# A change to a kernel

A Trainium2 kernel in raw Bass. Each change is traced through the code before it is run; then its result is given, and at the end why.

## The inputs

From the reference program:

~~~python
kernel_name = 'mk_decoder_preln_d1_seqx_r4_80c261'
~~~

The reference program's inputs, by name, type and shape:

~~~text
x: float32 [16, 256, 512]
ctx_2048: float32 [16, 256, 512]
L0_attn_w_qkv: float32 [512, 1536]
L0_attn_w_out: float32 [512, 512]
L0_attn_decay_param: float32 [16]
L0_xattn_encoding: float32 [2, 1, 1, 512, 16]
L0_xattn_Wq: float32 [256, 256]
L0_xattn_bq: float32 [256]
L0_xattn_Wk: float32 [256, 256]
L0_xattn_bk: float32 [256]
L0_xattn_Wv: float32 [256, 256]
L0_xattn_bv: float32 [256]
L0_xattn_Wm: float32 [256, 256]
L0_xattn_bm: float32 [256]
L0_ffn_router_w: float32 [8, 512]
L0_ffn_w1: float32 [8, 704, 512]
L0_ffn_w2: float32 [8, 512, 352]
~~~

## The kernel

This version passes the check below. Parts that the changes do not touch are left out, as marked.

~~~python
import concourse.bass as bass
from concourse import mybir
from contextlib import ExitStack
FP32 = mybir.dt.float32
FP32R = mybir.dt.float32r
BF16 = mybir.dt.bfloat16
I32 = mybir.dt.int32
U32 = mybir.dt.uint32
ALU = mybir.AluOpType
ACT = mybir.ActivationFunctionType
AX = mybir.AxisListType
P = 128
B, T, HID = 16, 256, 512
TT = T // P
HC = HID // P
H = 16
LN_EPS = 1e-05
DEN_EPS = 1e-06
class Count:
    def __init__(self, engine, sem):
        self.engine, self.sem, self.base, self.n = engine, sem, 0, 0
    def inc(self, instruction):
        instruction.then_inc(self.sem, 1)
        self.n += 1
        return self.base + self.n
    def wait(self, value):
        self.engine.wait_ge(self.sem, value)
    def link(self, instruction):
        self.wait(self.inc(instruction))
# ... lines 30 to 39 left out
def build_stage_a(nc, x, w_qkv, w_out, decay_rows, ident_in, head_sum_in, head_spread_in, x1, xn1):
    with ExitStack() as ctx:
        def sb(name, shape, dt=FP32):
            return ctx.enter_context(nc.sbuf_tensor("a_" + name, shape, dt))
        def pb(name, shape=(P, 512), dt=FP32):
            return ctx.enter_context(nc.psum_tensor("a_" + name, list(shape), dt))
        def sem(name):
            return ctx.enter_context(nc.semaphore("a_" + name))
# ... lines 48 to 117 left out
        W_LO_BY_POOL = (HC - 1,)
# ... lines 119 to 130 left out
            def _(sp):
                sp.dma_start(x_in[:], x[0].rearrange("(t p) n -> p t n", p=P)).then_inc(x_loaded, 16)
                sp.dma_start(ident[:], ident_in).then_inc(consts_in, 16)
                sp.dma_start(decay_p[:], decay_rows).then_inc(consts_in, 16)
                for k in range(HC):
                    sp.dma_start(weights[:, k, 0:3 * HID], w_qkv[k * P:(k + 1) * P, :]).then_inc(w_in[k], 16)
                    sp.dma_start(weights[:, k, 3 * HID:], w_out[k * P:(k + 1) * P, :]).then_inc(w_in[k], 16)
                sp.dma_start(head_sum[:], head_sum_in).then_inc(consts_in, 16)
                sp.dma_start(head_spread[:], head_spread_in).then_inc(consts_in, 16)
                def body(b, par, prev, nxt):
                    if nxt:
                        sp.wait_ge(x_free, b + 2)
                        sp.dma_start(x_in[:], x[bass.ds(b + 1, 1)].rearrange("a (t p) n -> p (a t) n", p=P)) \
                          .then_inc(x_loaded, 16)
                    if prev:
                        sp.wait_ge(res_free, b)
                        sp.dma_start(x_res[:], x[bass.ds(b - 1, 1)].rearrange("a (t p) n -> p (a t) n", p=P)) \
                          .then_inc(res_loaded, 16)
                        sp.wait_ge(x1_ready, b)
                        sp.dma_start(x1[bass.ds(b - 1, 1)].rearrange("a (t p) n -> p (a t) n", p=P), x1_sb[:]) \
                          .then_inc(stored, 16)
                        sp.wait_ge(xn1_ready, b)
                        sp.dma_start(xn1[bass.ds(b - 1, 1)].rearrange("a (t p) n -> p (a t) n", p=P), xn1_sb[:]) \
                          .then_inc(stored, 16)
                per_iteration(sp, body)
                sp.wait_ge(stored, 32 * B + 32)
            @block.gpsimd
            def _(pool):
                pool.memset(half[:], -0.5).then_inc(rstd_ready, 1)
                pool.wait_ge(rstd_ready, 1)
                def rstd_of(b):
                    pool.wait_ge(var_ready, b + 1)
                    pool.tensor_tensor(rstd[:], var_eps[:], half[:], ALU.pow).then_inc(rstd_ready, 1)
                def body(b, par, prev, nxt):
                    if nxt:
                        rstd_of(b + 1)
                    if prev:
                        pool.wait_ge(var1_ready, b)
                        pool.tensor_tensor(rstd1[:], var_eps1[:], half[:], ALU.pow).then_inc(rstd1_ready, 1)
                rstd_of(0)
                for k in W_LO_BY_POOL:
                    split_weights(pool, k)
                per_iteration(pool, body)
# ... lines 174 to 239 left out
            def _(act):
                act.wait_ge(consts_in, 64)
                act.activation(decay_1[:], decay_p[:], ACT.Exp, scale=-1.0).then_inc(exp_ready, 1)
                def keep_xT(b, par):
                    for t in range(TT):
                        act.wait_ge(xt_full, 2 * b + t + 1)
                        act.copy(xT_hi[:, par, :, t * P:(t + 1) * P],
                                 ps_t[t][:].rearrange("p (c q) -> p c q", c=HC)).then_inc(xt_rounded, 1)
                def round_o(b, par):
                    for g in range(2):
                        act.wait_ge(w_free, 5 * b + 3 + g)
                        act.copy(o_hi[:, 2 * g:2 * g + 2, :], q_kv[:, par, 2 * g:2 * g + 2, :]).then_inc(o_rounded, 1)
                def body(b, par, prev, nxt):
                    for c in range(HC):
                        if nxt is not None:
                            act.wait_ge(qk_full, 4 * b + c + 1)
                            act.activation(e_qk[:, c % 2], ps_qk[c % 2][:].rearrange("p (r t) -> p r t", r=2), ACT.Exp) \
                               .then_inc(exp_ready, 1)
                        if prev and c == 1:
                            round_o(b - 1, 1 - par)
                        if nxt and c == 2:
                            keep_xT(b + 1, 1 - par)
                for k in range(HC):
                    if k == 1:
                        keep_xT(0, 0)
                    act.wait_ge(w_in[k], 32)
                    act.copy(w_hi[:, k, :], weights[:, k, :]).then_inc(w_rounded, 1)
                per_iteration(act, body)
# ... lines 268 to 378 left out
                    last = chain.inc(dve.tensor_scalar(decay[:, c, :], decay[:, c, :], decay_1[:, c:c + 1], None, ALU.mult))
                chain.wait(last)
                turn = 4 * 4 + 2 * 3
                body(0, 0, False, True)
                before = chain.n
                with dve.Fori(0, (B - 2) // 2) as i:
                    chain.base = i * (2 * turn)
                    assert body(i * 2 + 1, 1, True, True) == turn
                    assert body(i * 2 + 2, 0, True, True) == turn
                chain.base = 0
                chain.n = before + (B - 2) * turn
                body(B - 1, 1, True, False)
                body(B, 0, True, None)
HD = 16
N = HID
NJ = N // P
VH = 2 * HD + 1
RING = 4
LAG = 2
Q_PARTS = (0, 1, 2, 0, 1, 0)
K_PARTS = (0, 0, 0, 1, 1, 2)
ROWS = len(Q_PARTS) * HD
MAX_ROWS = 3
def build_stage_b(nc, x1, xn1, ctx_in, wq, wk, wv, wm, bq_rows, bk_rows, bv_rows, bm_cols, enc, router_t, ident_in,
                  x2, xn2, logits):
    with ExitStack() as ctx:
        def sb(name, shape, dt=FP32):
            return ctx.enter_context(nc.sbuf_tensor("b_" + name, shape, dt))
        def pb(name, shape=(P, 512), dt=FP32):
            return ctx.enter_context(nc.psum_tensor("b_" + name, list(shape), dt))
        def sem(name):
            return ctx.enter_context(nc.semaphore("b_" + name))
        def dram(name, shape, dt=FP32):
            return nc.dram_tensor("b_" + name, shape, dt, kind="Internal").ap()
        MH = H // 2 * NJ
        w_q, w_k, w_v, w_m = (sb(n, [P, TT, T]) for n in ("w_q", "w_k", "w_v", "w_m"))
        bias_qk = sb("bias_qk", [P, 2 * T])
        bias_v = sb("bias_v", [P, T])
        bias_m = sb("bias_m", [P, TT])
        cos_f = sb("cos_f", [P, NJ, HD])
        sin_f = sb("sin_f", [P, NJ, HD])
        w_router = sb("w_router", [P, HC, 8])
        ident = sb("ident", [P, P])
        half = sb("half", [P, TT])
        xn = sb("xn", [P, TT, HID])
        ctx_sb = sb("ctx_sb", [P, TT, HID])
        stats2 = sb("stats2", [P, TT, 6])
        mean_var2 = sb("mean_var2", [P, TT, 2])
        var_eps2 = sb("var_eps2", [P, TT])
        rstd2 = sb("rstd2", [P, TT])
        qk_b = sb("qk_b", [P, 2 * T])
        rot = sb("rot", [P, 2, 2 * T])
        qk_rot = sb("qk_rot", [P, NJ, 2 * T])
        parts = sb("parts", [P, 4, 3, N], BF16)
        q_stack = sb("q_stack", [ROWS + MAX_ROWS, 2, H, N], BF16)
        k_stack = sb("k_stack", [ROWS + MAX_ROWS, 2, H, N], BF16)
        v_sb = sb("v_sb", [P, 2, NJ, H, VH], FP32R)
        v_full = qk_b[:].rearrange("p (j h d) -> p j h d", j=2, d=HD)
        row_max = sb("row_max", [P, 2, P])
        neg_rest = sb("neg_rest", [MH, P])
        neg_parts = sb("neg_parts", [MH, MAX_ROWS, P], BF16)
        probs = sb("probs", [P, RING, 2, N])
        probs_hi = sb("probs_hi", [P, RING, 2, N], FP32R)
        probs_lo = sb("probs_lo", [P, RING, 2, N], FP32R)
        o_sb = sb("o_sb", [VH, 2, 4, N])
        sums = sb("sums", [P, H * N // P])
        rsums = sb("rsums", [P, H * N // P])
        o_cat = sb("o_cat", [P, TT, N])
        x2_sb = sb("x2_sb", [P, TT, HID])
        r_cat = x2_sb
        xn2_sb = sb("xn2_sb", [P, TT, HID])
        x_res = xn2_sb
        xn2_T = rot[:].rearrange("p t (c q) -> p t c q", c=HC)
        parts_dram = dram("parts_dram", (2, 2, 3, P, N), BF16)
        neg_dram = dram("neg_dram", (MAX_ROWS, H * N), BF16)
        o_dram = dram("o_dram", (H, HD, N))
        o_lo_dram = dram("o_lo_dram", (H, HD, N))
        sum_dram = dram("sum_dram", (H, N))
        rsum_dram = dram("rsum_dram", (H, N))
        rsum16_dram = dram("rsum16_dram", (H, HD, N))
        ps_s = [pb(f"ps_s{i}", (P, 2 * N)) for i in range(2)]
        ps_o = [pb(f"ps_o{i}") for i in range(2)]
        ps_w = [pb(f"ps_w{i}") for i in range(2)]
        consts_in = sem("consts_in")
        xn_loaded, ctx_loaded, res_loaded = sem("xn_loaded"), sem("ctx_loaded"), sem("res_loaded")
        inputs_free = sem("inputs_free")
        half_ready = sem("half_ready")
        var2_ready, rstd2_ready = sem("var2_ready"), sem("rstd2_ready")
        w_full = sem("w_full")
        w_free = sem("w_free")
        rot_ready = sem("rot_ready")
        parts_ready = sem("parts_ready")
        parts_stored = [sem(f"parts_stored{i}") for i in range(2)]
        stacks_in = [sem(f"stacks_in{i}") for i in range(2)]
        v_ready = sem("v_ready")
        max_ready = sem("max_ready")
        neg_ready, neg_stored = sem("neg_ready"), sem("neg_stored")
        neg_in = [sem(f"neg_in{i}") for i in range(2)]
        s_full = sem("s_full")
        e_ready = sem("e_ready")
        hi_ready = sem("hi_ready")
        lo_ready = sem("lo_ready")
        pv_done = sem("pv_done")
        o_kept = sem("o_kept")
        o_stored = [sem(f"o_stored{i}") for i in range(2)]
        o_loaded, o_added, sums_loaded = sem("o_loaded"), sem("o_added"), sem("sums_loaded")
        rsums_ready, rsums_moved, r_loaded = sem("rsums_ready"), sem("rsums_moved"), sem("r_loaded")
        o_ready = sem("o_ready")
        o_used = sem("o_used")
        x2_ready, xn2_ready = sem("x2_ready"), sem("xn2_ready")
        x2_stored = sem("x2_stored")
        xn2T_ready = sem("xn2T_ready")
        s_dve = sem("dve")
        passed, pool_passed = sem("passed"), sem("pool_passed")
        def maxima_of(first, end):
            return tuple(("max", k) for k in range(first, end))
        STEPS = {
            0: (("qk", 0),) + maxima_of(32, 36), 1: maxima_of(36, 42), 2: (("qk", 1),) + maxima_of(42, 46),
            3: maxima_of(46, 52), 4: (("qk", 2),) + maxima_of(52, 57), 5: maxima_of(57, 64),
            6: (("neg", 1), ("qk", 3)), 7: (("split", 0), ("merge", 0), ("merge", 1)),
            8: (("split", 1), ("v", 0)), 9: (("norm2", 0), ("split", 2), ("split", 3)),
            10: (("v", 1), ("turn2", 0), ("turn2", 1)) + maxima_of(0, 4), 11: maxima_of(4, 11),
            12: (("route", 0),) + maxima_of(11, 17), 13: maxima_of(17, 24), 14: maxima_of(24, 32), 15: (("neg", 0),),
        }
        HALF = H // 2 * NJ
        FOR_NEXT = 4 + 4 + 2 + HALF + 1
        FOR_OWN = HALF + 1
        FOR_PREVIOUS = 2 + 2 + 1
        def offset_of(name, k):
            if name in ("merge", "norm2", "turn2", "route"):
                return -1
            return 0 if (name, k) == ("neg", 1) or (name == "max" and k >= HALF) else 1
        def steps_beside(h, prev, own, nxt):
            wanted = {-1: prev, 0: own, 1: nxt}
            return [(name, k, offset_of(name, k)) for name, k in STEPS[h] if wanted[offset_of(name, k)]]
        def head_before(b, par, h):
            return (b, par, h - LAG) if h >= LAG else (b - 1, 1 - par, h - LAG + H)
        def interleaved(main, beside):
            order, done = [], 0
            for n, item in enumerate(main):
                order.append(item)
                upto = (n + 1) * len(beside) // len(main)
                order += beside[done:upto]
                done = upto
            return order + beside[done:]
        def batches(engine, body, count=None, turn=0):
            body(0, 0, False, True)
            before = count.n if count else 0
            with engine.Fori(0, (B - 2) // 2) as i:
                for k in range(2):
                    if count:
                        count.base = i * (2 * turn)
                    body(i * 2 + 1 + k, 1 - k, True, True)
                    if count:
                        assert count.n - before == (k + 1) * turn, (count.n - before, turn)
            if count:
                count.base, count.n = 0, before + (B - 2) * turn
            body(B - 1, 1, True, False)
            body(B, 0, True, None)
        def rows(ap, b):
            return ap[bass.ds(b, 1)].rearrange("a (t p) n -> p (a t) n", p=P)
        with nc.Block() as block:
            @block.sync
            def _(sp):
                def wait(s, value):
                    sp.wait_ge(s, value)
                    sp.sem_inc(passed, 1)
                def load_inputs(b):
                    if not isinstance(b, int) or b >= 1:
                        wait(inputs_free, b)
                    sp.dma_start(xn[:], rows(xn1, b)).then_inc(xn_loaded, 16)
                    sp.dma_start(ctx_sb[:], rows(ctx_in, b)).then_inc(ctx_loaded, 16)
                def parts_out(b, half, side):
                    n = 2 * half + side
                    wait(parts_ready, 4 * b + n + 1)
                    sp.dma_start(parts_dram[side, half].rearrange("s p n -> p s n"),
                                 parts[:, n]).then_inc(parts_stored[side], 16)
                def restack(b, par, half, side):
                    wait(parts_stored[side], 32 * b + 16 * half + 16)
                    heads = slice(half * H // 2, (half + 1) * H // 2)
                    stack, order = ((q_stack, Q_PARTS), (k_stack, K_PARTS))[side]
                    for first, end in ((0, 3), (3, 5), (5, 6)):
                        part = order[first]
# ... lines 562 to 566 left out
                            src = channels[part:part + 1].to_broadcast([n, HD, H // 2 * N])
                        sp.dma_start(stack[first * HD:end * HD, par, heads, :].rearrange("q h n -> q (h n)"), src) \
                          .then_inc(stacks_in[half], 16)
                def max_rows(b, par, half):
                    heads = slice(half * H // 2, (half + 1) * H // 2)
                    wait(neg_ready, 2 * b + half + 1)
                    sp.dma_start(neg_dram[:, half * MH * P:(half + 1) * MH * P].rearrange("s (r n) -> r s n", n=P),
                                 neg_parts[:]).then_inc(neg_stored, 16)
                    wait(neg_stored, 32 * b + 16 * half + 16)
                    sp.dma_start(q_stack[ROWS:ROWS + MAX_ROWS, par, heads, :],
                                 neg_dram.rearrange("s (h n) -> s h n", h=H)[:, heads]).then_inc(neg_in[half], 16)
                def outputs_in(b):
                    wait(o_stored[0], 96 * b + 96 + 48)
                    wait(o_stored[1], 96 * b + 96 + 48)
                    wait(o_used, b + 1)
                    sp.dma_start(sums[:], sum_dram.rearrange("h (q n) -> (h q) n", n=H * N // P)).then_inc(sums_loaded, 16)
                    sp.dma_start(o_cat[:], o_dram.rearrange("(t h) d n -> (h d) t n", t=TT)).then_inc(o_loaded, 16)
                    if not isinstance(b, int) or b >= 1:
                        wait(xn2T_ready, 2 * b)
                        wait(x2_stored, 32 * b + 32)
                    sp.dma_start(x_res[:], rows(x1, b)).then_inc(res_loaded, 16)
                def rsums_out(b):
                    if not isinstance(b, int) or b >= 1:
                        wait(r_loaded, 16 * b)
                    wait(rsums_ready, b + 1)
                    sp.dma_start(rsum_dram.rearrange("h (q n) -> (h q) n", n=H * N // P), rsums[:]).then_inc(rsums_moved, 16)
                def rsums_spread(b):
                    wait(rsums_moved, 32 * b + 16)
                    sp.dma_start(rsum16_dram, rsum_dram.unsqueeze(1).to_broadcast([H, HD, N])).then_inc(rsums_moved, 16)
                def rsums_in(b):
                    wait(rsums_moved, 32 * b + 32)
                    sp.dma_start(r_cat[:], rsum16_dram.rearrange("(t h) d n -> (h d) t n", t=TT)).then_inc(r_loaded, 16)
                def results_out(b):
                    wait(x2_ready, b + 1)
                    sp.dma_start(rows(x2, b), x2_sb[:]).then_inc(x2_stored, 16)
                    wait(xn2_ready, b + 1)
                    sp.dma_start(rows(xn2, b), xn2_sb[:]).then_inc(x2_stored, 16)
                load_inputs(0)
                for tile, src in ((w_q, wq), (w_k, wk), (w_v, wv), (w_m, wm)):
                    sp.dma_start(tile[:], src.rearrange("(c p) n -> p c n", p=P)).then_inc(consts_in, 16)
                for tile, src in ((bias_qk[:, 0:T], bq_rows), (bias_qk[:, T:2 * T], bk_rows), (bias_v[:], bv_rows)):
                    sp.dma_start(tile, src.to_broadcast([P, T])).then_inc(consts_in, 16)
                sp.dma_start(cos_f[:], enc[0].rearrange("(j p) d -> p j d", p=P)).then_inc(consts_in, 16)
                sp.dma_start(sin_f[:], enc[1].rearrange("(j p) d -> p j d", p=P)).then_inc(consts_in, 16)
                sp.dma_start(w_router[:], router_t.rearrange("(c p) e -> p c e", p=P)).then_inc(consts_in, 16)
                sp.dma_start(ident[:], ident_in).then_inc(consts_in, 16)
                sp.dma_start(bias_m[:], bm_cols).then_inc(consts_in, 16)
                for half in range(2):
                    for side in range(2):
                        parts_out(0, half, side)
                    for side in range(2):
                        restack(0, 0, half, side)
                def body(b, par, has_results, prev, nxt):
                    if nxt:
                        load_inputs(b + 1)
                    if has_results:
                        results_out(b - 2)
                    if nxt is not None:
                        max_rows(b, par, 0)
                    if prev:
                        outputs_in(b - 1)
                        rsums_out(b - 1)
                        rsums_spread(b - 1)
                        rsums_in(b - 1)
                    if nxt is not None:
                        max_rows(b, par, 1)
                    if nxt:
                        if prev:
                            wait(s_full, b * (2 * H))
                        for half in range(2):
                            for side in range(2):
                                parts_out(b + 1, half, side)
                            for side in range(2):
                                restack(b + 1, 1 - par, half, side)
                body(0, 0, False, False, True)
                body(1, 1, False, True, True)
                with sp.Fori(0, (B - 4) // 2) as i:
                    body(i * 2 + 2, 0, True, True, True)
                    body(i * 2 + 3, 1, True, True, True)
                body(B - 2, 0, True, True, True)
                body(B - 1, 1, True, True, False)
                body(B, 0, True, True, None)
                results_out(B - 1)
                wait(x2_stored, 32 * B + 32)
            @block.gpsimd
            def _(pool):
                pool.memset(half[:], -0.5).then_inc(half_ready, 1)
                pool.wait_ge(half_ready, 1)
                def wait(s, value):
                    pool.wait_ge(s, value)
                    pool.sem_inc(pool_passed, 1)
                def remainder(b, h, m):
                    pair = 2 * h + m
                    pool.wait_ge(hi_ready, 2 * H * b + pair + 1)
                    at = pair % RING
                    pool.tensor_tensor(probs_lo[:, at], probs[:, at], probs_hi[:, at], ALU.subtract).then_inc(lo_ready, 1)
                def body(b, par, prev, nxt):
                    for h in range(H):
                        if nxt is not None:
                            for m in range(2):
                                remainder(b, h, m)
                        if h == 3 and prev:
                            wait(o_loaded, 16 * b)
                            pool.dma_start(o_cat[:], o_lo_dram.rearrange("(t h) d n -> (h d) t n", t=TT), accum_op=ALU.add) \
                                .then_inc(o_added, 16)
                        if h == 5 and prev:
                            pool.wait_ge(o_added, 16 * b)
                            pool.wait_ge(r_loaded, 16 * b)
                            pool.tensor_tensor(o_cat[:], o_cat[:], r_cat[:], ALU.mult).then_inc(o_ready, 1)
                        if h == 7 and prev:
                            pool.wait_ge(var2_ready, b)
                            pool.tensor_tensor(rstd2[:], var_eps2[:], half[:], ALU.pow).then_inc(rstd2_ready, 1)
                batches(pool, body)
            @block.scalar
            def _(act):
                for s in o_stored:
                    act.sem_inc(s, 48)
                act.sem_inc(e_ready, 2)
                act.sem_inc(o_kept, 2)
                def exps(b, par, h, m):
                    pair = 2 * h + m
                    act.wait_ge(s_full, 2 * H * b + pair + 1)
                    act.wait_ge(pv_done, 2 * H * b + pair + 1)
                    act.activation(probs[:, pair % RING], ps_s[m][:].rearrange("p (m n) -> p m n", m=2),
                                   ACT.Exp, scale=HD ** -0.5).then_inc(e_ready, 1)
                def rounded(b, h, m):
                    pair = 2 * h + m
                    act.wait_ge(e_ready, 2 * H * b + pair + 3)
                    act.copy(probs_hi[:, pair % RING], probs[:, pair % RING]).then_inc(hi_ready, 1)
                def keep(b, h, first):
                    g = h // 4
                    stored = o_stored[g % 2]
                    if h % 4 == 0:
                        act.wait_ge(stored, 96 * b + 48 * (g // 2) + 48)
                    act.wait_ge(pv_done, 2 * H * b + 2 * h + 2 + RING)
                    act.copy(o_sb[:, g % 2, h % 4, :], ps_o[h % 2][0:VH, :]).then_inc(o_kept, 1)
                    if h % 4 == 3:
                        if g == 0 and not first:
                            act.wait_ge(o_added, 16 * b)
                            act.wait_ge(sums_loaded, 16 * b)
                        act.wait_ge(o_kept, H * b + h + 3)
                        heads = slice(4 * g, 4 * g + 4)
                        act.dma_start(o_dram[heads].rearrange("h d n -> d h n"), o_sb[0:HD, g % 2]).then_inc(stored, 16)
                        act.dma_start(sum_dram[heads].unsqueeze(0), o_sb[HD:HD + 1, g % 2]).then_inc(stored, 16)
                        act.dma_start(o_lo_dram[heads].rearrange("h d n -> d h n"), o_sb[HD + 1:VH, g % 2]).then_inc(stored, 16)
                def body(b, par, prev, nxt):
                    for h in range(H):
                        if nxt is not None:
                            for m in range(2):
                                exps(b, par, h, m)
                                rounded(b, h, m)
                        if (prev if h < LAG else nxt is not None):
                            before, _, head = head_before(b, par, h)
                            keep(before, head, not prev)
                batches(act, body)
            @block.tensor
            def _(pe):
                uses = Count(pe, w_full)
                def bank():
                    pe.wait_ge(w_free, uses.base + uses.n + 1)
                    return ps_w[uses.n % 2]
                def project_qk(b, j):
                    w = bank()
                    for side, (src, weight) in enumerate(((xn, w_q), (ctx_sb, w_k))):
                        for c in range(TT):
                            last = pe.matmul(w[:, side * T:(side + 1) * T], src[:, c, j * P:(j + 1) * P], weight[:, c, :],
                                             start=(c == 0), stop=(c == TT - 1))
                    uses.inc(last)
                def project_v(b, i):
                    w = bank()
                    for k in range(2):
                        j = 2 * i + k
                        for c in range(TT):
                            last = pe.matmul(w[:, k * T:(k + 1) * T], ctx_sb[:, c, j * P:(j + 1) * P], w_v[:, c, :],
                                             start=(c == 0), stop=(c == TT - 1))
                    uses.inc(last)
# ... lines 743 to 751 left out
                def maxima(b, par, h, j):
                    if h % (H // 2) == 0 and j == 0:
                        pe.wait_ge(stacks_in[h // (H // 2)], 96 * b + 96)
                    w = bank()
                    uses.inc(pe.matmul(w[:], q_stack[0:ROWS, par, h, j * P:(j + 1) * P], k_stack[0:ROWS, par, h, :],
                                       start=True, stop=True))
                def transpose_max(b, half):
                    pe.wait_ge(max_ready, 2 * b + half + 1)
                    w = bank()
                    uses.inc(pe.transpose(w[:, 0:P], row_max[:, half, :], ident[:]))
                def scores(b, par, h, j):
                    m = j // 2
                    if h % (H // 2) == 0 and j == 0:
                        pe.wait_ge(neg_in[h // (H // 2)], 16 * b + 16)
                    if h == 0 and j == 0:
                        pe.wait_ge(v_ready, 2 * b + 2)
                    if j % 2 == 0:
                        pe.wait_ge(e_ready, 2 * H * b + 2 * h + m + 1)
                    last = pe.matmul(ps_s[m][:, (j % 2) * N:(j % 2 + 1) * N], k_stack[:, par, h, j * P:(j + 1) * P],
                                     q_stack[:, par, h, :], start=True, stop=True)
                    if j % 2:
                        last.then_inc(s_full, 1)
                def probs_v(b, par, h, j):
                    m, k = j // 2, j % 2
                    pair = 2 * h + m
                    if j == 0:
                        pe.wait_ge(o_kept, H * b + h + 1)
                    if k == 0:
                        pe.wait_ge(lo_ready, 2 * H * b + pair + 1)
                    v = v_sb[:, par, j, h, :]
                    pe.matmul(ps_o[h % 2][0:VH, :], v, probs_hi[:, pair % RING, k, :], start=(j == 0), stop=False)
                    last = pe.matmul(ps_o[h % 2][0:VH, :], v, probs_lo[:, pair % RING, k, :], start=False, stop=(j == NJ - 1))
                    if k:
                        last.then_inc(pv_done, 1)
                def merge(b, t):
                    if t == 0:
                        pe.wait_ge(o_ready, b + 1)
                    w = bank()
                    for c in range(TT):
                        last = pe.matmul(w[:], w_m[:, c, t * P:(t + 1) * P], o_cat[:, c, :], start=(c == 0), stop=(c == TT - 1))
                    uses.inc(last)
                def transpose_xn2(b, t):
                    if t == 0:
                        pe.wait_ge(xn2_ready, b + 1)
                    w = bank()
                    for c in range(HC):
                        last = pe.transpose(w[:, c * P:(c + 1) * P], xn2_sb[:, t, c * P:(c + 1) * P], ident[:])
                    uses.inc(last)
                def route(b):
                    pe.wait_ge(xn2T_ready, 2 * b + 2)
                    w = bank()
                    for t in range(TT):
                        for c in range(HC):
                            last = pe.matmul(w[:, t * 8:(t + 1) * 8], xn2_T[:, t, c, :], w_router[:, c, :],
                                             start=(c == 0), stop=(c == HC - 1))
                    uses.inc(last)
                def step(name, k, b, par):
                    if name == "qk":
                        if k == 0:
                            pe.wait_ge(xn_loaded, 16 * b + 16)
                            pe.wait_ge(ctx_loaded, 16 * b + 16)
                        project_qk(b, k)
                    elif name == "split":
                        transpose_qk(b, k)
                    elif name == "v":
                        project_v(b, k)
                    elif name == "max":
                        maxima(b, par, k // NJ, k % NJ)
                    elif name == "neg":
                        transpose_max(b, k)
                    elif name == "merge":
                        merge(b, k)
                    elif name == "turn2":
                        transpose_xn2(b, k)
                    elif name == "route":
                        route(b)
                def body(b, par, prev, nxt):
                    for h in range(H):
                        main = []
                        for m in range(2):
                            if (prev if h < LAG else nxt is not None):
                                main += [("probs_v", 2 * m, 0), ("probs_v", 2 * m + 1, 0)]
                            if nxt is not None:
                                main += [("scores", 2 * m, 0), ("scores", 2 * m + 1, 0)]
                        for name, k, off in interleaved(main, steps_beside(h, prev, nxt is not None, nxt)):
                            if name == "scores":
                                scores(b, par, h, k)
                            elif name == "probs_v":
                                probs_v(*head_before(b, par, h), k)
                            else:
                                step(name, k, b + off, (par + off) % 2)
                pe.wait_ge(consts_in, 16 * 12)
                for h in range(H):
                    for name, k, _ in steps_beside(h, False, False, True):
                        step(name, k, 0, 0)
                batches(pe, body, uses, FOR_NEXT + FOR_OWN + FOR_PREVIOUS)
            @block.vector
            def _(dve):
                chain = Count(dve, s_dve)
                taken = Count(dve, w_free)
                def bank():
                    dve.wait_ge(w_full, taken.base + taken.n + 1)
                    return ps_w[taken.n % 2]
                def pairs_of(ap):
                    return ap.rearrange("p (g k r h) -> p g k r h", g=4, r=2, h=H // 2)
                def rotate(b, j):
                    w = bank()
                    mark = taken.inc(dve.tensor_tensor(qk_b[:], w[:], bias_qk[:], ALU.add))
                    taken.wait(mark + 2)
                    dve.tensor_tensor(rot[:, 0].rearrange("p (g d h) -> p g d h", g=4, d=HD),
                                      qk_b[:].rearrange("p (g d h) -> p g d h", g=4, d=HD),
                                      cos_f[:, j, :].unsqueeze(1).unsqueeze(3).to_broadcast([P, 4, HD, H // 2]), ALU.mult)
                    t, o = pairs_of(qk_b[:]), pairs_of(rot[:, 1])
                    sin = sin_f[:, j, :].rearrange("p (k r) -> p k r", r=2)
                    for r in range(2):
                        last = dve.tensor_tensor(o[:, :, :, r], t[:, :, :, 1 - r],
                                                 sin[:, :, r].unsqueeze(1).unsqueeze(3).to_broadcast([P, 4, HD // 2, H // 2]),
                                                 ALU.mult)
                    chain.link(last)
                    dve.tensor_tensor(qk_rot[:, j, :], rot[:, 0], rot[:, 1], ALU.add).then_inc(rot_ready, 1)
                def split(b, t):
                    w = bank()
                    if t == 0 and (not isinstance(b, int) or b >= 1):
                        for side in range(2):
                            dve.wait_ge(parts_stored[side], 32 * b)
                    p = parts[:, t]
                    chain.link(dve.tensor_copy(p[:, 0, :], w[:]))
                    mark = taken.inc(dve.tensor_tensor(qk_b[:], w[:], p[:, 0, :], ALU.subtract))
                    taken.wait(mark + 2)
                    chain.link(dve.tensor_copy(p[:, 1, :], qk_b[:]))
                    dve.tensor_tensor(p[:, 2, :], qk_b[:], p[:, 1, :], ALU.subtract).then_inc(parts_ready, 1)
                    dve.wait_ge(parts_ready, 4 * b + t + 1)
                def keep_v(b, par, i):
                    w = bank()
                    mark = taken.inc(dve.tensor_tensor(
                        v_full, w[:].rearrange("p (j h d) -> p j h d", j=2, d=HD),
                        bias_v[:].rearrange("p (h d) -> p h d", d=HD).unsqueeze(1).to_broadcast([P, 2, H, HD]), ALU.add))
                    taken.wait(mark + 2)
                    v = v_sb[:, par, 2 * i:2 * i + 2]
                    chain.link(dve.tensor_copy(v[:, :, :, 0:HD], v_full))
                    chain.link(dve.tensor_tensor(v[:, :, :, HD + 1:VH], v_full, v[:, :, :, 0:HD], ALU.subtract))
                    dve.sem_inc(v_ready, 1)
                    if i == 1:
                        dve.sem_inc(inputs_free, 1)
                def reduce_max(b, h, j):
                    w = bank()
                    at = h % (H // 2) * NJ + j
                    mark = taken.inc(dve.tensor_reduce(row_max[:, h // (H // 2), at:at + 1], w[:], AX.X, ALU.max))
                    if h % (H // 2) == H // 2 - 1 and j == NJ - 1:
                        taken.wait(mark + 2)
                        dve.sem_inc(max_ready, 1)
                def negate_max(b, half):
                    w = bank()[0:MH, 0:P]
                    if half or not isinstance(b, int) or b >= 1:
                        dve.wait_ge(neg_stored, 32 * b + 16 * half)
                    chain.link(dve.tensor_scalar(neg_parts[:, 0, :], w, -1.0, None, ALU.mult))
                    mark = taken.inc(dve.scalar_tensor_tensor(neg_rest[:], w, -1.0, neg_parts[:, 0, :], ALU.mult, ALU.subtract))
                    taken.wait(mark + 2)
                    chain.link(dve.tensor_copy(neg_parts[:, 1, :], neg_rest[:]))
                    dve.tensor_tensor(neg_parts[:, 2, :], neg_rest[:], neg_parts[:, 1, :], ALU.subtract).then_inc(neg_ready, 1)
                def reciprocals(b):
                    dve.wait_ge(sums_loaded, 16 * b + 16)
                    dve.reciprocal(rsums[:], sums[:]).then_inc(rsums_ready, 1)
                def residual(b, t):
                    if t == 0:
                        dve.wait_ge(res_loaded, 16 * b + 16)
                        dve.wait_ge(x2_stored, 32 * b + 32)
                    w = bank()
                    mark = taken.inc(dve.scalar_tensor_tensor(x2_sb[:, t, :], w[:], bias_m[:, t:t + 1], x_res[:, t, :],
                                                              ALU.add, ALU.add))
                    if t < TT - 1:
                        return
                    taken.wait(mark + 2)
                    dve.sem_inc(x2_ready, 1)
                    dve.sem_inc(o_used, 1)
                    chain.link(layer_norm_stats(dve, chain, x2_sb, stats2, mean_var2))
                    dve.tensor_scalar(var_eps2[:], mean_var2[:, :, 1], LN_EPS, None, ALU.add).then_inc(var2_ready, 1)
                def norm2_apply(b):
                    dve.wait_ge(rstd2_ready, b + 1)
                    for t in range(TT):
                        last = dve.tensor_scalar(xn2_sb[:, t, :], x2_sb[:, t, :], mean_var2[:, t, 0:1], rstd2[:, t:t + 1],
                                                 ALU.subtract, ALU.mult)
                    last.then_inc(xn2_ready, 1)
                def keep_xn2_T(b, t):
                    w = bank()
                    taken.inc(dve.tensor_copy(xn2_T[:, t], w[:].rearrange("p (c q) -> p c q", c=HC)))
                    taken.wait(taken.base + taken.n + 2)
                    dve.sem_inc(xn2T_ready, 1)
                def keep_logits(b):
                    w = bank()
                    taken.inc(dve.tensor_copy(logits[:, bass.ds(b * TT, TT), :],
                                              w[:, 0:TT * 8].rearrange("p (t e) -> p t e", t=TT)))
                TURN = 4 + 4 * 2 + 4 + 2 * 2 + 3
                def step(name, k, b, par):
                    if name == "qk":
                        rotate(b, k)
                    elif name == "split":
                        split(b, k)
                    elif name == "v":
                        keep_v(b, par, k)
                    elif name == "max":
                        reduce_max(b, k // NJ, k % NJ)
                    elif name == "neg":
                        negate_max(b, k)
                    elif name == "merge":
                        residual(b, k)
                    elif name == "norm2":
                        norm2_apply(b)
                    elif name == "turn2":
                        keep_xn2_T(b, k)
                    elif name == "route":
                        keep_logits(b)
                def body(b, par, prev, nxt):
                    first = chain.n
                    for h in range(H):
                        if h == 3 and prev:
                            reciprocals(b - 1)
                        for name, k, off in steps_beside(h, prev, nxt is not None, nxt):
                            step(name, k, b + off, (par + off) % 2)
                    return chain.n - first
                chain.link(dve.memset(v_full, 1.0))
                for par in range(2):
                    chain.inc(dve.tensor_copy(v_sb[:, par, :, :, HD], v_full[:, 0, 0:NJ, :].rearrange("p j h -> p j h")))
                chain.inc(dve.memset(row_max[:], 0.0))
                chain.link(dve.memset(k_stack[ROWS:ROWS + MAX_ROWS], 1.0))
                for s, n in ((w_free, 2), (pv_done, RING), (o_used, 1), (x2_stored, 32)):
                    dve.sem_inc(s, n)
                dve.wait_ge(consts_in, 16 * 12)
                for j in range(NJ):
                    even = sin_f[:, j, :].rearrange("p (k r) -> p k r", r=2)[:, :, 0]
                    last = chain.inc(dve.tensor_scalar(even, even, -1.0, None, ALU.mult))
                chain.wait(last)
                for h in range(H):
                    for name, k, _ in steps_beside(h, False, False, True):
                        step(name, k, 0, 0)
                body(0, 0, False, True)
                before, used = chain.n, taken.n
                with dve.Fori(0, (B - 2) // 2) as i:
                    for k in range(2):
                        chain.base, taken.base = i * (2 * TURN), i * (2 * (FOR_NEXT + FOR_OWN + FOR_PREVIOUS))
                        assert body(i * 2 + 1 + k, 1 - k, True, True) == TURN
                chain.base, chain.n = 0, before + (B - 2) * TURN
                taken.base, taken.n = 0, used + (B - 2) * (FOR_NEXT + FOR_OWN + FOR_PREVIOUS)
                body(B - 1, 1, True, False)
                body(B, 0, True, None)
E = 8
TOP = 2
F = 352
FC = (F + P - 1) // P
TOKENS = B * T
TILES = TOKENS // P
PAIRS = TOP * TILES
BLOCKS = PAIRS + E - 1
NOBODY = 2 * TOKENS
def build_stage_c(nc, xn2, logits, w1_t, w2_t, ident_in, before_in, numbers_in, out):
    with ExitStack() as ctx:
        def sb(name, shape, dt=FP32):
            return ctx.enter_context(nc.sbuf_tensor("c_" + name, shape, dt))
        def pb(name, shape=(P, 512), dt=FP32):
            return ctx.enter_context(nc.psum_tensor("c_" + name, list(shape), dt))
        def sem(name):
            return ctx.enter_context(nc.semaphore("c_" + name))
        W1 = HC * 2 * F
        W2 = FC * HID
        w1_sb = sb("w1", [P, E * W1])
        w2_sb = sb("w2", [P, E * W2])
        w1_hi = sb("w1_hi", [P, HC, 2 * F], FP32R)
        w1_lo = sb("w1_lo", [P, HC, 2 * F], FP32R)
        w2_hi = sb("w2_hi", [P, FC, HID], FP32R)
        w2_lo = sb("w2_lo", [P, FC, HID], FP32R)
        ident = sb("ident", [P, P])
        before = sb("before", [P, 2, P])
        numbers = sb("numbers", [P, P])
        token = sb("token", [P, TILES])
        best_at = sb("best_at", [P, TILES, E], U32)
        choice = sb("choice", [P, TOP, TILES])
        gap = sb("gap", [P, TILES])
        gate = sb("gate", [P, TOP, TILES])
        ones = sb("ones", [P, TILES])
        count_i = sb("count_i", [P, E], I32)
        n_blocks = sb("n_blocks", [P, E])
        block_end = sb("block_end", [P, E])
        start = sb("start", [P, E])
        place = sb("place", [P, TILES, E])
        pos = sb("pos", [P, TOP, TILES])
        pos_i = sb("pos_i", [P, TOP, TILES], I32)
        part_i = sb("part_i", [P, 2, TOP, TILES], I32)
        block_row = sb("block_row", [P, 2, TOP, TILES])
        expert = sb("expert", [1, BLOCKS])
        expert_i = sb("expert_i", [1, BLOCKS], I32)
        ids = sb("ids", [P, BLOCKS], I32)
        gates = sb("gates", [P, BLOCKS])
        id_in = sb("id_in", [P, 2], I32)
        id_out = sb("id_out", [P, 2], I32)
        xb = sb("xb", [P, 2, HID])
        xbT_hi = sb("xbT_hi", [P, 2, HC, P], FP32R)
        xbT_lo = sb("xbT_lo", [P, 2, HC, P], FP32R)
        silu = sb("silu", [P, 2, F])
        hidden = sb("hidden", [P, 2, FC * P])
        hiddenT_hi = sb("hiddenT_hi", [P, FC, P], FP32R)
        hiddenT_lo = sb("hiddenT_lo", [P, FC, P], FP32R)
        yb = sb("yb", [P, 2, HID])
        def over(buffer, first, rows, shape):
            size = 1
            for n in shape:
                size *= n
            flat = buffer[0:rows].rearrange("p k n -> p (k n)")[:, first:first + size]
            names = "abc"[:len(shape)]
            return flat.rearrange(f"p ({' '.join(names)}) -> p {' '.join(names)}", **dict(zip(names, shape)))
        best = over(xb, 0, P, (TILES, E))
        both = over(xb, TILES * E, P, (TILES, E))
        chosen = over(xb, 2 * TILES * E, P, (TOP, TILES, E))
# ... lines 1064 to 1092 left out
        def done(i):
            return i + 3
        def up_done(i):
            return HC * i + 2 * HC
        def down_done(i):
            return FC * i + 2 * FC
        def expert_of(engine, i):
            return engine.value_load(expert_i[0:1, bass.ds(i, 1)], min_val=0, max_val=E - 1)
        def w1_chunk(e, c):
            return w1_sb[:, bass.ds(e * W1 + c * 2 * F, 2 * F)]
        def w2_chunk(e, c):
            return w2_sb[0:rows_of(c), bass.ds(e * W2 + c * HID, HID)]
        def rows_of(c):
            return min(P, F - c * P)
# ... lines 1107 to 1118 left out
            def _(sp):
                sp.dma_start(ident[:], ident_in).then_inc(consts_in, 16)
                sp.dma_start(before[:], before_in).then_inc(consts_in, 16)
                sp.dma_start(numbers[:], numbers_in).then_inc(consts_in, 16)
                for e in range(E):
                    sp.dma_start(w1_sb[:, e * W1:(e + 1) * W1].rearrange("p (c n) -> p c n", c=HC),
                                 w1_t[e].rearrange("(c p) n -> p c n", p=P)).then_inc(w_in, 16)
                    for c in range(FC):
                        k = min(P, F - c * P)
                        sp.dma_start(w2_sb[0:k, e * W2 + c * HID:e * W2 + (c + 1) * HID],
                                     w2_t[e, c * P:c * P + k, :]).then_inc(w_in, 16)
            @block.gpsimd
            def _(pool):
                pool.iota(token[:], [[P, TILES]], base=-NOBODY, channel_multiplier=1,
                          allow_small_or_imprecise_dtypes=True).then_inc(token_ready, 1)
                def wait(s, value):
                    pool.wait_ge(s, value)
                    pool.sem_inc(passed, 1)
                def gather(i, par):
                    wait(xT_full, done(i - 2))
                    pool.tensor_copy(id_in[:, par:par + 1], ids[:, bass.ds(i, 1)]).then_inc(id_ready, 1)
                    wait(id_ready, i + 1)
                    pool.indirect_dma_start(xb[:, par, :], None, xn2, bass.IndirectOffsetOnAxis(ap=id_in[:, par:par + 1].bitcast(U32), axis=0),
                                            bounds_check=last_token, oob_is_err=False).then_inc(gathered[par], 16)
                def scatter(i, par):
                    if not isinstance(i, int) or i >= 1:
                        wait(scattered, 16 * i)
                    pool.tensor_copy(id_out[:, par:par + 1], ids[:, bass.ds(i, 1)]).then_inc(id_out_ready, 1)
                    wait(id_out_ready, i + 1)
                    wait(y_ready, done(i))
                    pool.indirect_dma_start(out, bass.IndirectOffsetOnAxis(ap=id_out[:, par:par + 1].bitcast(U32), axis=0), yb[:, par, :], None,
                                            bounds_check=last_token, oob_is_err=False, compute_op=ALU.add).then_inc(scattered, 16)
                def split_w1_last(i):
                    e = expert_of(pool, i)
                    wait(w1_rounded, HC * i + HC)
                    pool.tensor_tensor(w1_lo[:, HC - 1, :], w1_chunk(e, HC - 1), w1_hi[:, HC - 1, :], ALU.subtract) \
                        .then_inc(w1_split_last, 1)
                def split_w2_last(i):
                    c = FC - 1
                    e = expert_of(pool, i)
                    wait(w2_rounded, FC * i + FC)
                    pool.tensor_tensor(w2_lo[0:rows_of(c), c, :], w2_chunk(e, c), w2_hi[0:rows_of(c), c, :], ALU.subtract) \
                        .then_inc(w2_split_last, 1)
                def body(i, par, prev, nxt, nxt2):
                    if prev and (not isinstance(i, int) or i >= 2):
                        scatter(i - 2, par)
                    if prev:
                        split_w2_last(i - 1)
                    if nxt2:
                        gather(i + 2, par)
                    if nxt:
                        split_w1_last(i + 1)
                last_token = pool.to_reg(TOKENS - 1)
                pool.wait_ge(plan_ready, 1)
                gather(0, 0)
                gather(1, 1)
                split_w1_last(0)
                blocks(pool, body)
                scatter(BLOCKS - 1, (BLOCKS - 1) % 2)
                pool.wait_ge(scattered, 16 * BLOCKS)
# ... lines 1179 to 1198 left out
                def gathers_of(i, par):
                    return (i - par) * 8 + 16
# ... lines 1201 to 1252 left out
            def _(act):
                act.wait_ge(gap_ready, 1)
                act.activation(gate[:, 1, :], gap[:], ACT.Exp).then_inc(gate_ready, 1)
                def keep_xT(i, par):
                    act.wait_ge(xT_full, done(i))
                    if not isinstance(i, int) or i >= 2:
                        act.wait_ge(w1_used, up_done(i - 2))
                    act.copy(xbT_hi[:, par], ps_xT[:].rearrange("p (c q) -> p c q", c=HC)).then_inc(xT_rounded, 1)
                def keep_hT(i):
                    act.wait_ge(hT_full, done(i))
                    act.wait_ge(w2_used, down_done(i - 1))
                    act.copy(hiddenT_hi[:], ps_hT[:, 0:FC * P].rearrange("p (c q) -> p c q", c=FC)).then_inc(hT_rounded, 1)
                def round_w1(i, e, c):
                    act.wait_ge(w1_used, HC * i + c + 1)
                    act.copy(w1_hi[:, c, :], w1_chunk(e, c)).then_inc(w1_rounded, 1)
                def round_w2(i, e, c):
                    act.wait_ge(w2_used, FC * i + c + 1)
                    act.copy(w2_hi[0:rows_of(c), c, :], w2_chunk(e, c)).then_inc(w2_rounded, 1)
                def body(i, par, prev, nxt, nxt2):
                    if nxt:
                        e_next = expert_of(act, i + 1)
                        round_w1(i + 1, e_next, 0)
                        round_w1(i + 1, e_next, 1)
                    if prev:
                        keep_hT(i - 1)
                    if nxt:
                        keep_xT(i + 1, 1 - par)
                        round_w1(i + 1, e_next, 2)
                        round_w1(i + 1, e_next, 3)
                    if nxt is not None:
                        act.wait_ge(g_full, done(i))
                        act.wait_ge(hidden_ready, done(i - 2))
                        act.activation(silu[:, par, :], ps_g[par][:, 0:F], ACT.Silu).then_inc(silu_ready, 1)
                        e = expert_of(act, i)
                        for c in range(FC):
                            round_w2(i, e, c)
                keep_xT(0, 0)
                act.wait_ge(plan_ready, 1)
                act.wait_ge(w_in, 16 * (1 + FC) * E)
                first = expert_of(act, 0)
                for c in range(HC):
                    round_w1(0, first, c)
                blocks(act, body)
# ... lines 1296 to 1418 left out
def build(nc, x, ctx_in, w_qkv, w_out, decay_rows, enc, wq, bq, wk, bk, wv, bv, wm, bm, router_t, w1_t, w2_t,
          ident, head_sum, head_spread, before, numbers, out):
    x1 = nc.dram_tensor("x1", (B, T, HID), FP32, kind="Internal").ap()
    xn1 = nc.dram_tensor("xn1", (B, T, HID), FP32, kind="Internal").ap()
    xn2 = nc.dram_tensor("xn2", (B, T, HID), FP32, kind="Internal").ap()
    with nc.sbuf_tensor("logits", [P, TILES, E], FP32) as logits:
# ... lines 1425 to 1428 left out
def kernel(**inputs):
# ... lines 1430 to 1434 left out
    def head_major(w):
        return w.reshape(HD, H, -1).transpose(2, 1, 0).reshape(-1, HD * H)
    def in_halves(w):
        return w.reshape(HD, 2, H // 2, -1).transpose(3, 1, 0, 2).reshape(-1, HD * H)
    head_sum = (_np.arange(HC)[:, None] * 4 + _np.arange(P) // 32)[:, :, None] == _np.arange(H)
    head_sum = head_sum.transpose(1, 0, 2).astype(_np.float32)
    arrays = {
# ... lines 1442 to 1453 left out
        "numbers": _np.tile(_np.arange(P, dtype=_np.float32), (P, 1)),
# ... lines 1455 to 1457 left out
    args = [nc.dram_tensor(k, v.shape, _mybir.dt.from_np(v.dtype), kind="ExternalInput").ap() for k, v in arrays.items()]
    out = nc.dram_tensor("out", (B, T, HID), FP32, kind="ExternalOutput").ap()
# ... lines 1460 to 1463 left out
~~~

## The check

Each version is built for the chip and then run in the instruction-level simulator with its race detector on. The run must end, and the outputs must be finite and agree with the reference within bounds. A version can fail by a data race, a semaphore race, a deadlock, NaN or inf, wrong values, a read of memory that it has not written, or a refusal by the build. The simulator fills memory that was never written with NaN and refuses most reads of bytes that still belong to an earlier tile.

## Change 1, to the kernel above

~~~diff
--- before.py
+++ after.py
@@ -463,6 +463,7 @@
         xn_loaded, ctx_loaded, res_loaded = sem("xn_loaded"), sem("ctx_loaded"), sem("res_loaded")
         inputs_free = sem("inputs_free")
         half_ready = sem("half_ready")
+        ones_ready = sem("ones_ready")
         var2_ready, rstd2_ready = sem("var2_ready"), sem("rstd2_ready")
         w_full = sem("w_full")
         w_free = sem("w_free")
@@ -652,6 +653,8 @@
             def _(pool):
                 pool.memset(half[:], -0.5).then_inc(half_ready, 1)
                 pool.wait_ge(half_ready, 1)
+                pool.memset(k_stack[ROWS:ROWS + MAX_ROWS], 1.0).then_inc(ones_ready, 1)
+                pool.wait_ge(ones_ready, 1)
                 def wait(s, value):
                     pool.wait_ge(s, value)
                     pool.sem_inc(pool_passed, 1)
@@ -844,6 +847,7 @@
                 for h in range(H):
                     for name, k, _ in steps_beside(h, False, False, True):
                         step(name, k, 0, 0)
+                pe.wait_ge(ones_ready, 1)
                 batches(pe, body, uses, FOR_NEXT + FOR_OWN + FOR_PREVIOUS)
             @block.vector
             def _(dve):
@@ -972,8 +976,7 @@
                 chain.link(dve.memset(v_full, 1.0))
                 for par in range(2):
                     chain.inc(dve.tensor_copy(v_sb[:, par, :, :, HD], v_full[:, 0, 0:NJ, :].rearrange("p j h -> p j h")))
-                chain.inc(dve.memset(row_max[:], 0.0))
-                chain.link(dve.memset(k_stack[ROWS:ROWS + MAX_ROWS], 1.0))
+                chain.link(dve.memset(row_max[:], 0.0))
                 for s, n in ((w_free, 2), (pv_done, RING), (o_used, 1), (x2_stored, 32)):
                     dve.sem_inc(s, n)
                 dve.wait_ge(consts_in, 16 * 12)
~~~

### Trace

1. Hunks in order.
 - `ones_ready = sem("ones_ready")` adds one semaphore to stage B.
 - Pool gains `pool.memset(k_stack[ROWS:ROWS + MAX_ROWS], 1.0).then_inc(ones_ready, 1)` and `pool.wait_ge(ones_ready, 1)`, after the `half` memset. It touches `k_stack` partitions 96 to 98, as ROWS = 6 * 16 = 96.
 - PE gains `pe.wait_ge(ones_ready, 1)` between its prologue and `batches`.
 - DVE loses the `k_stack` memset; `row_max` goes from `chain.inc` to `chain.link`.

2. Semaphore budget. Counting stage B's printed `sem(...)` calls, lists included, gives 45, and the new one makes 46. The Trainium skill's overview gives 256 semaphores per NeuronCore, and of the 256 on the core some are reserved. Stages A and B each open their own `ExitStack`. Room is ample.

3. Legality of the Pool memset. `k_stack` is `sb("k_stack", [ROWS + MAX_ROWS, 2, H, N], BF16)`, so 99 partitions; the slice 96:99 stays inside. Per partition it covers 2 * 16 * 512 = 16384 bf16, 32768 bytes, all in SBUF. The skill's GPSIMD page lists `memset` among Pool's operations and forbids only PSUM. The start, partition 96, is a quadrant start, dim 0 steps one row, and 1.0 is exact in bf16. Nothing is refused here.

4. Do all readers of rows 96 to 98 come after the write? Only `scores` uses `k_stack[:, par, h, ...]` with all 99 partitions. `maxima` reads `k_stack[0:ROWS, par, h, :]`, rows 0 to 95. The PE prologue runs `steps_beside(h, False, False, True)`: names qk, split, v, max and neg with offset 1, never scores. The first `scores(0, 0, 0, 0)` is inside `batches`, after `pe.wait_ge(ones_ready, 1)`. That semaphore's sole increment is attached to the memset, so it marks completion. A middle trip, b = 7 with par = 1, and the last, b = 15 with par = 1, read the same constant rows; the memset covers both par values and all 16 heads. No read precedes the fill.

5. What orders the memset against other writes of `k_stack`? Formerly DVE finished it before its first `split`, so `parts_ready`, and hence `restack`, followed it. Now Pool is not ordered with SP's `restack`. Do they overlap? The destinations are `stack[first * HD:end * HD, par, heads, :]` with (0,3), (3,5), (5,6): partitions 0:48, 48:80 and 80:96. The memset starts at 96. Part of `restack`, its source selection, is left out, but the destination line is printed. `max_rows` writes rows 96:99 of `q_stack`, a different tensor. The lost order guards no shared byte, and `maxima` in the prologue, possibly running beside the memset, stops at row 95.

6. Semaphore race on `ones_ready`? One increment to 1 and two waits for 1, both outside any `Fori`; no clear appears in the printed lines. Only that increment can meet either wait.

7. Deadlock? Pool reaches the memset after waiting for its own `half` memset, with no dependence on PE. PE waiting longer holds back `s_full`, while Pool's next wait, `hi_ready`, comes later in Pool's order than the `ones_ready` increment. No cycle forms.

8. DVE chain counts. Previously: `v_full` 1, two copies 2 and 3, `row_max` 4, `k_stack` 5 with a wait for 5. Now `row_max` is 4 and linked, waiting for 4, which requires all four completions. Thus the `v_full[:, 0, 0:NJ, :]` reads end before `rotate` overwrites `qk_b`, and `row_max` is zero before `reduce_max` fills its columns. The initial `dve.sem_inc` calls still follow this wait.

9. Do later constants depend on the lost increment? `chain.wait(last)` uses the returned count. `before, used = chain.n, taken.n` is read after `body(0, ...)`, and both `chain.n` and hardware totals fall by one together. Inside the loop the bodies return differences, compared with TURN = 4 + 8 + 4 + 4 + 3 = 23, which the change leaves alone. `chain.base = i * (2 * TURN)` is relative as well. `layer_norm_stats` is left out, but its increments are unaltered.

10. Neighbours on Pool: the `half` memset and this one write different tensors; the next instruction is `remainder`, which reads `probs` and `probs_hi`. Shared-port contention with DVE only delays.

11. Weighing: no fault emerged. The riskiest access is PE's first `scores` read of `k_stack` rows 96 to 98, now filled by Pool; `pe.wait_ge(ones_ready, 1)` before `batches` closes it. The unordered `restack` beside it is separated by partition bounds. The forecast is that the version passes.

Verdict before the run: it passes the check (chance of passing: 92 in 100).

### Result

The version passed the check.

## Why change 1 passed

A near version failed with a data race:

~~~text
RaceCondition: Serialization hazard (Pool instruction with Q7 core 6 writing SBUF partitions 96-111 then Pool instruction with Q7 core 0 writing SBUF partitions 96-111): the earlier instruction is Pool instruction #40 and engine Pool is only synchronized with Pool instructions through #39 when the current instruction issues; two Q7 cores both reading, or both writing, the same 16 SBUF partitions at the same time can corrupt data and hang the Pool engine (seen on trn2 hardware). Make the Pool engine wait for the earlier instruction's completion before it issues the current one.
Earlier instruction:
[cut]
~~~

From that version to this one:

~~~diff
--- before.py
+++ after.py
@@ -653,6 +653,6 @@
             def _(pool):
                 pool.memset(half[:], -0.5).then_inc(half_ready, 1)
+                pool.wait_ge(half_ready, 1)
                 pool.memset(k_stack[ROWS:ROWS + MAX_ROWS], 1.0).then_inc(ones_ready, 1)
-                pool.wait_ge(half_ready, 1)
                 pool.wait_ge(ones_ready, 1)
                 def wait(s, value):
~~~

The change could most easily have broken between Pool's two memsets. `pool.memset(half[:], -0.5)` covers P = 128 partitions from partition 0, so Q7 core 6 writes partitions 96 to 111. `pool.memset(k_stack[ROWS:ROWS + MAX_ROWS], 1.0)` starts at ROWS = 6 * 16 = 96, and a Pool instruction's cores are counted from its start partition, so core 0 writes partitions 96 to 98. Two different cores then write one group of 16 partitions, although the tensors share no byte.

`pool.wait_ge(half_ready, 1)`, standing before the second memset, keeps this right: the increment is attached to the `half` memset, so its completion is awaited. The near version moved that line below the `k_stack` memset. Its message names core 6 and then core 0 on 96-111, with Pool synchronized only through the instruction before the earlier one; the pair is very likely these two memsets, since the differing lines reorder nothing else.

The deciding rule comes from the message: two cores both writing the same 16 partitions need a completion wait between them. The skill's GPSIMD page adds that consecutive Pool instructions are no barrier between cores. `pool.wait_ge(ones_ready, 1)` likewise separates the second memset from the first `remainder`, and PE's wait on `ones_ready` puts the fill before `scores`.

On a chip. No chip run of this version is shown, and a pass in the simulator leaves that open.

The trace in hindsight. Steps 4 and 8 soundly close the first `scores` read and the DVE chain; the recounts agree: 45 semaphores before the change, 32768 bytes, TURN 23.

The deciding hazard was missed. Step 10 closes the Pool neighbours with "write different tensors", which is true but does not answer two Q7 cores writing partitions 96 to 111. Step 7 mentions "waiting for its own `half` memset" only against deadlock. So the outcome was reached without its main protection, and step 11 names the `scores` read as riskiest instead.

The pass settles for the simulator that the unseen `restack` source lines and `layer_norm_stats` do no harm here.

To carry over. When a Pool memset starting at a nonzero partition is added after another Pool instruction, map both onto Q7 cores from their start partitions, and check that a completion wait or an explicit drain stands between them if different cores both write the same 16 partitions, even in different tensors.
